# A change to a kernel

A Trainium2 kernel in raw Bass. Each change is traced through the code before it is run; then its result is given, and at the end why.

## The inputs

From the reference program:

~~~python
kernel_name = 'mk_seq_postln_d4_jaxref_r8_ac17f0'
~~~

The reference program's inputs, by name, type and shape:

~~~text
L0_attn_x: float32 [8, 256, 128]
L0_attn_ig_w: float32 [8, 16, 16]
L0_attn_ig_b: float32 [8, 16]
L0_attn_ag_w: float32 [8, 16, 16]
L0_attn_ag_b: float32 [8, 16]
L0_attn_a_param: float32 [128]
L0_ffn_wqkv: float32 [2, 128, 1536]
L0_ffn_q_scale: float32 [2, 64]
L0_ffn_k_scale: float32 [2, 64]
L0_ffn_wo: float32 [2, 512, 128]
L0_ffn_ln_g: float32 [2, 128]
L0_ffn_ln_b: float32 [2, 128]
L0_ffn_w1: float32 [2, 128, 682]
L0_ffn_b1: float32 [2, 682]
L0_ffn_w2: float32 [2, 341, 128]
L0_ffn_b2: float32 [2, 128]
L1_attn_W_in: float32 [128, 512]
L1_attn_conv_w: float32 [256, 1, 4]
L1_attn_conv_b: float32 [256]
L1_attn_W_xproj: float32 [256, 33]
L1_attn_w_dt: float32 [256]
L1_attn_b_dt: float32 [256]
L1_attn_A_log: float32 [256, 16]
L1_attn_D_param: float32 [256]
L1_attn_W_out: float32 [256, 128]
L1_ffn_w_router: float32 [128, 32]
L1_ffn_w_gate: float32 [32, 128, 128]
L1_ffn_w_up: float32 [32, 128, 128]
L1_ffn_w_down: float32 [32, 128, 128]
L2_attn_la_wqs: float32 [16, 128, 64]
L2_attn_la_wks: float32 [16, 128, 64]
L2_attn_la_wvs: float32 [16, 128, 64]
L2_attn_la_pw: float32 [1024, 128]
L2_attn_la_pb: float32 [128]
L2_attn_la_g: float32 [128]
L2_attn_la_b: float32 [128]
L2_attn_lf_w1: float32 [128, 512]
L2_attn_lf_b1: float32 [512]
L2_attn_lf_w2: float32 [512, 128]
L2_attn_lf_b2: float32 [128]
L2_attn_lf_g: float32 [128]
L2_attn_lf_b: float32 [128]
L2_attn_sa_wqs: float32 [16, 128, 64]
L2_attn_sa_wks: float32 [16, 128, 64]
L2_attn_sa_wvs: float32 [16, 128, 64]
L2_attn_sa_pw: float32 [1024, 128]
L2_attn_sa_pb: float32 [128]
L2_attn_sa_g: float32 [128]
L2_attn_sa_b: float32 [128]
L2_attn_pf_w1: float32 [128, 512]
L2_attn_pf_b1: float32 [512]
L2_attn_pf_w2: float32 [512, 128]
L2_attn_pf_b2: float32 [128]
L2_attn_pf_g: float32 [128]
L2_attn_pf_b: float32 [128]
L2_ffn_router_w: float32 [8, 128]
L2_ffn_rg: float32 [8, 128, 512]
L2_ffn_ru: float32 [8, 128, 512]
L2_ffn_rd: float32 [8, 512, 128]
L2_ffn_sg: float32 [128, 1024]
L2_ffn_su: float32 [128, 1024]
L2_ffn_sd: float32 [1024, 128]
L3_attn_w_qkv: float32 [128, 384]
L3_attn_w_o: float32 [128, 128]
L3_attn_log_xi: float32 [16]
L3_ffn_weight: float32 [128, 128]
L3_ffn_alpha: float32 [1]
L3_ffn_bias: float32 [128]
~~~

## The kernel

This version passes the check below. Parts that the changes do not touch are left out, as marked.

~~~python
from collections import namedtuple
from contextlib import ExitStack
import numpy as np
import concourse.bass as bass
from concourse import mybir
F32 = mybir.dt.float32
I32 = mybir.dt.int32
BF16 = mybir.dt.bfloat16
ALU = mybir.AluOpType
ACT = mybir.ActivationFunctionType
AX = mybir.AxisListType
P = 128
B, L, D = 8, 256, 128
T = B * L
NT = T // P
TPB = L // P
# ... lines 17 to 22 left out
HCH = [(0, 128), (128, 128), (256, HID - 256)]
# ... lines 24 to 28 left out
SLOTS = E1 * C1
# ... lines 30 to 35 left out
        self.sem, self.per = sem, per
    def at(self, i, c):
        return i * self.per + c + 1
def settle(eng, s):
    eng.sem_inc(s.settled.sem, 1)
class Shared:
    pass
def open_stage(nc, pool, spec):
    signals = {}
    engines = (nc.sync, nc.scalar, nc.vector, nc.gpsimd)
    for k, (sem, word) in enumerate(zip(pool, spec.split(), strict=False)):
        name, per = word.split(":")
        engines[k % len(engines)].sem_inc(sem, 1)
        signals[name] = Signal(sem, int(per))
    assert len(signals) == len(spec.split())
    nc.all_engine_barrier()
    return group(**signals)
# ... lines 53 to 87 left out
    at, off = {}, 0
    for n, a in tables().items():
        at[n] = (off, a.shape[1])
        off += a.shape[1]
    return at, off
NORM = "settled:0 y_ready:1 stats:1 agg:1 var_eps:1 rstd:1 xn_ready:1 xnT_ready:1 x_updated:1 kept:1"
def norm_dve(dve, s, n, i, y, turned=True):
    norm_stats(dve, s, n, i, y)
    norm_apply(dve, s, n, i, y, turned)
# ... lines 97 to 100 left out
        last = dve.bn_stats(n.st[:, t, :], y[:, t, :])
# ... lines 102 to 106 left out
        last = dve.bn_aggr(n.mv[:, t, :], n.st[:, t, :])
# ... lines 108 to 115 left out
        last = dve.tensor_scalar(n.xn[:, t, :], y[:, t, :], n.mv[:, t, 0:1], n.rstd[:, t:t + 1],
                                 ALU.subtract, ALU.mult)
    last.then_inc(s.xn_ready.sem, 1)
def norm_pool(pool, s, n, i):
    norm_rstd(pool, s, n, i)
    if n.keep:
        pool.wait_ge(s.xn_ready.sem, s.xn_ready.at(i, 1))
        settle(pool, s)
        pool.tensor_copy(n.x_tok[:, bass.ds(i * L, L)], n.xn[:, :, :].rearrange("p t d -> p (t d)"))\
            .then_inc(s.kept.sem, 1)
# ... lines 126 to 131 left out
def norm_pe(pe, s, n, i, psT):
    pe.wait_ge(s.xn_ready.sem, s.xn_ready.at(i, 1))
    for t in range(TPB):
        last = pe.transpose(psT[:, t * P:(t + 1) * P], n.xn[:, t, :], n.ident)
    last.then_inc(s.xnT_ready.sem, 1)
def norm_act(act, s, i, psT, dst, scale=1.0, bias=0.0):
    act.wait_ge(s.xnT_ready.sem, s.xnT_ready.at(i, 1))
    settle(act, s)
    act.activation(dst, psT, ACT.Identity, scale=scale, bias=bias).then_inc(s.x_updated.sem, 1)
def norm_buffers(ctx, nc, net, keep=False, in_psum=True):
    sb = lambda name, shape: ctx.enter_context(nc.sbuf_tensor(net.name(name), shape, F32))
    return group(st=sb("n_st", [P, TPB, 6]), mv=sb("n_mv", [P, TPB, 2]), ve=sb("n_ve", [P, TPB]),
                           rstd=sb("n_rstd", [P, TPB]), xn=sb("n_xn", [P, TPB, D]), neghalf=net.neghalf, eps=net.eps,
                           ident=net.tab("ident"), x_tok=net.x_tok, keep=keep, in_psum=in_psum)
# ... lines 146 to 153 left out
def stage_load(nc, net, io):
    s = open_stage(nc, net.pool, "xT_ps:4 xT_done:4 zero:1 in16:1 const:1 blocks0:1")
    with nc.Block() as block:
        @block.sync
        def _(sp):
# ... lines 159 to 166 left out
            H, W = io["L0_attn_ig_w"].shape[0:2]
# ... lines 168 to 196 left out
def stage_recurrence(nc, net, io):
    with ExitStack() as ctx:
        sb = lambda name, shape: ctx.enter_context(nc.sbuf_tensor(net.name(name), shape, F32))
        gx, ga, a, m, p = (sb(n, [P, T]) for n in ("gx", "ga", "a_shift", "mult", "prefix"))
        first, later = sb("first", [P, T]), sb("later", [P, T])
# ... lines 202 to 209 left out
        H, W = io["L0_attn_ig_w"].shape[0:2]
# ... lines 211 to 326 left out
def stage_local_attention(nc, net, io, l, src, dst):
    with ExitStack() as ctx:
        sb = lambda name, shape: ctx.enter_context(nc.sbuf_tensor(net.name(name), shape, F32))
        sb16 = lambda name, shape: ctx.enter_context(nc.sbuf_tensor(net.name(name), shape, BF16))
        CH, HF, HB = INNER // P, LDH // 2, LH // 2
        VW = LDH + 1
        hT = sb("hT", [P, 2, L])
        qsb, rope = sb("scales", [P, 2, LDH]), sb("rope", [P, TPB, 4, LDH])
        sq, rc, rs = (sb(n, [P, 2, INNER]) for n in ("squares", "rot_cos", "rot_sin"))
# ... lines 336 to 349 left out
        bank, ident = [b[:, :] for b in net.bank], net.tab("ident")
        X, M, S, O = bank[0:2], bank[2:4], bank[4:6], bank[6:8]
# ... lines 352 to 355 left out
        tok = lambda t: slice(t * P, (t + 1) * P)
# ... lines 357 to 661 left out
                def normalise(i, r):
                    of = [O[t][:, 0:HB * VW].rearrange("p (h d) -> p h d", d=VW) for t in range(TPB)]
                    for t in range(TPB):
                        dve.wait_ge(s.mixed.sem, s.mixed.at(i, 2 * r + t + 1))
                        dve.reciprocal(inv[:, 2 * r + t, :], of[t][:, :, LDH]).then_inc(s.row_inv.sem, 1)
                        if r == 0 and t == 0:
                            dve.wait_ge(s.oT_ps.sem, s.oT_ps.at(i, 0))
                        dve.wait_ge(s.row_inv.sem, s.row_inv.at(i, 2 * r + t + 1))
                        half = o[:, t, r * HB * LDH:(r + 1) * HB * LDH]
                        dve.tensor_tensor(heads(half), of[t][:, :, 0:LDH], inv[:, 2 * r + t, :].unsqueeze(2).to_broadcast([P, HB, LDH]), ALU.mult)\
                            .then_inc(s.o_ready.sem, 1)
# ... lines 673 to 709 left out
        sb = lambda name, shape: ctx.enter_context(nc.sbuf_tensor(net.name(name), shape, F32))
        n, nf = norm_buffers(ctx, nc, net), norm_buffers(ctx, nc, net)
        hT, hn, z, z1 = sb("hT", [P, L]), sb("hn", [P, T]), sb("z", [P, L]), sb("z1", [P, L])
        gate, u = sb("gate", [P, len(HCH), L]), sb("u", [P, len(HCH), L])
# ... lines 714 to 716 left out
        ident, sm = net.tab("ident"), net.small
# ... lines 718 to 819 left out
        sb = lambda name, shape: ctx.enter_context(nc.sbuf_tensor(net.name(name), shape, F32))
# ... lines 821 to 867 left out
def stage_scan(nc, net, io, xc, sz):
    with ExitStack() as ctx:
        sb = lambda name, shape, dt=F32: ctx.enter_context(nc.sbuf_tensor(net.name(name), shape, dt))
        R = 4
        G = 512
# ... lines 873 to 875 left out
        xs, dt_row = sb("xs", [P, L]), sb("dt_row", [1, 2, G])
# ... lines 877 to 890 left out
        bank, ident = net.bank, net.tab("ident")
        row = lambda k: slice(2 * NS * k, 2 * NS * (k + 1))
        pick = lambda k: sel[:, k:k + 1].to_broadcast([P, P])
        flat = lambda ap: ap.rearrange("p c t -> p (c t)")
        both = lambda ap: ap.unsqueeze(1).to_broadcast([P, 2, L])
# ... lines 896 to 902 left out
        with nc.Block() as block:
# ... lines 904 to 1001 left out
            def _(act):
# ... lines 1003 to 1030 left out
                for n_done, func, scale, bias in ((0, ACT.Exp, -1.0, 0.0), (groups, ACT.Ln, 1.0, 1.0)):
                    for g in range(groups):
                        of = delta[:, :, group_of(g)]
# ... lines 1034 to 1064 left out
            def _(dve):
# ... lines 1066 to 1122 left out
                def gate(i):
# ... lines 1124 to 1162 left out
def slots_of(dve, link, b, pre, hot, index, trash, capacity, scatter, gather, accepted):
# ... lines 1164 to 1169 left out
    link(dve.tensor_copy(gather, b.kept))
    link(dve.tensor_tensor(b.slot, b.slot, trash, ALU.subtract))
    link(dve.tensor_tensor(b.slot, b.slot, accepted, ALU.mult))
    link(dve.tensor_tensor(b.slot, b.slot, trash, ALU.add))
    link(dve.tensor_copy(scatter, b.slot))
# ... lines 1175 to 1181 stand in the diff
        scatter, gather = sb("scatter", [P, NT], I32), sb("gather", [P, NT], I32)
        KT = SLOTS // P
# ... lines 1184 to 1197 stand in the diff
                if j >= 2:
                    pe.wait_ge(s.y_sb.sem, s.y_sb.at(0, j - 1))
                for k in range(4):
                    e = 4 * j + k
                    last = pe.matmul(bank[4 + j % 2][0:C1, k * P:(k + 1) * P], hid[:, j % 2, k * C1:(k + 1) * C1], net.moe_w[2][:, e, :], start=True, stop=True)
                last.then_inc(s.y_ps.sem, 1)
            @block.tensor
            def _(pe):
# ... lines 1206 to 1210 left out
                flat = hot[:, :, :].rearrange("p t e -> p (t e)")
# ... lines 1212 to 1221 left out
                for j in range(STEPS):
                    for w, ps, done in ((net.moe_w[0], 0, s.g_ps), (net.moe_w[1], 2, s.u_ps)):
                        if j == 0:
                            pe.wait_ge(s.rowsT.sem, s.rowsT.at(0, 5))
                        if j >= 2:
                            pe.wait_ge(s.hid.sem, s.hid.at(0, j - 1))
                        for k in range(4):
                            e = 4 * j + k
                            last = pe.matmul(bank[ps + j % 2][:, k * C1:(k + 1) * C1], w[:, e, :], rowsT[:, e * C1:(e + 1) * C1], start=True, stop=True)
                        last.then_inc(done.sem, 1)
# ... lines 1232 to 1240 stand in the diff
            @block.scalar
            def _(act):
                act.wait_ge(s.shifted.sem, s.shifted.at(0, 1))
                act.activation(prob[:, :, :], prob[:, :, :], ACT.Exp).then_inc(s.exp.sem, 1)
                for g in range(KT // 4):
                    act.wait_ge(s.rowsT_ps.sem, s.rowsT_ps.at(0, g + 1))
                    act.activation(rowsT[:, g * 512:(g + 1) * 512], bank[g][:, :], ACT.Copy).then_inc(s.rowsT.sem, 1)
                for j in range(STEPS):
                    act.wait_ge(s.g_ps.sem, s.g_ps.at(0, j + 1))
                    if j >= 2:
                        act.wait_ge(s.hid.sem, s.hid.at(0, j - 1))
                    act.activation(act_g[:, j % 2, :], bank[j % 2][:, 0:4 * C1], ACT.Silu).then_inc(s.silu.sem, 1)
# ... lines 1253 to 1260 stand in the diff
                def link(ins):
                    count[0] += 1
                    ins.then_inc(s.v.sem, 1)
                    dve.wait_ge(s.v.sem, s.v.at(0, count[0]))
                dve.wait_ge(s.logits.sem, s.logits.at(0, 1))
# ... lines 1266 to 1276 left out
                slots_of(dve, link, b, pre[:, :, :], hot[:, :, :], index[:, :], net.tab("trash")[:, 0:NT], C1,
                         scatter[:, :], gather[:, :], acc[:, :])
                link(dve.tensor_tensor(gate[:, :], gate[:, :], acc[:, :], ALU.mult))
                dve.nop().then_inc(s.slots.sem, 1)
                for j in range(STEPS):
                    dve.wait_ge(s.silu.sem, s.silu.at(0, j + 1))
                    dve.wait_ge(s.u_ps.sem, s.u_ps.at(0, j + 1))
# ... lines 1284 to 1298 stand in the diff
                pool.wait_ge(net.zeroed, net.zero_ready)
                for t in range(NT):
                    pool.indirect_dma_start(net.slots[0], bass.IndirectOffsetOnAxis(ap=scatter[:, t:t + 1], axis=0),
                                            net.x_tok[:, t * P:(t + 1) * P], None).then_inc(moved, 16)
# ... lines 1303 to 1311 stand in the diff
                    for to, of, done in net.loads2:
                        sp.dma_start(to, of).then_inc(done, 16)
                sp.wait_ge(moved, 16 * NT)
                sp.dma_start(rows[:, :, :], net.slots[0][0:SLOTS, :].rearrange("(k p) d -> p k d", p=P)).then_inc(net.rows_in, 16)
                sp.wait_ge(s.y_sb.sem, s.y_sb.at(0, STEPS))
                sp.dma_start(net.slots_out[0].rearrange("(e c) d -> c e d", c=C1), y[0:C1, :, :]).then_inc(stored, 16)
    close_stage(nc, net.pool)
def stage_mha(nc, net, w, mask, src, dst, load=()):
    with ExitStack() as ctx:
        sb = lambda name, shape: ctx.enter_context(nc.sbuf_tensor(net.name(name), shape, F32))
        K = 4
# ... lines 1323 to 1330 left out
        xs, x_tok = sb("xs", [P, K, P]), sb("x_rows", [P, 2, D])
        S, A = sb("prob", [P, AH, NL]), sb("probT", [P, 2, HW])
        top, tot, inv = sb("top", [P, AH]), sb("total", [P, AH]), sb("inv", [P, AH])
        st, mv, ve, rstd, xn = sb("st", [P, 6]), sb("mv", [P, 2, 2]), sb("ve", [P, 2]), sb("rstd", [P, 2]), sb("xn", [P, 2, D])
# ... lines 1335 to 1337 left out
        bank, ident = net.bank, net.tab("ident")
# ... lines 1339 to 1351 left out
        with nc.Block() as block:
# ... lines 1353 to 1366 left out
            def _(pe):
# ... lines 1368 to 1375 left out
                part = lambda j, h: turned[row(h), (8 * j + h // 2) * P:(8 * j + h // 2 + 1) * P]
# ... lines 1377 to 1389 left out
                def ring(i, k, first, last):
                    for n, what, m, g in items(k, first, last):
                        to = bank[n % 2]
# ... lines 1393 to 1436 left out
            def _(act):
# ... lines 1438 to 1447 left out
                def ring(i, here):
                    for n, what, m, g in here:
                        act.wait_ge(s.ring_ps.sem, s.ring_ps.at(i, n + 1))
                        if what == "n":
                            settle(act, s)
                            act.activation(dst[:, bass.ds(i * K * P + m * P, P)], bank[n % 2][:, 0:P], ACT.Identity,
                                           scale=w.g[:, :], bias=w.b[:, :]).then_inc(s.ring.sem, 1)
# ... lines 1455 to 1528 left out
def stage_relu_mlp(nc, net, w, x, final, order, order_to):
    with ExitStack() as ctx:
        sb = lambda name, shape: ctx.enter_context(nc.sbuf_tensor(net.name(name), shape, F32))
        n, nf = norm_buffers(ctx, nc, net), norm_buffers(ctx, nc, net, keep=True)
        C = DI // P
        xs, x0, z, hid = sb("xs", [P, L]), sb("x0", [P, L]), sb("z", [P, L]), sb("hid", [P, C, L])
        s = open_stage(nc, net.pool, f"xs_ready:1 x0_ready:1 h_ps:{C} hid:{C} " + NORM + " " + prefixed("f_", NORM))
        f = part(s, "f_")
        bank, ident = net.bank, net.tab("ident")
# ... lines 1538 to 1613 left out
                    if behind:
                        norm_apply(dve, f, nf, i - 1, tiles(z_bank))
                skewed(dve, turn, final)
    close_stage(nc, net.pool)
# ... lines 1618 to 1624 stand in the diff
        scatter, gather = sb("scatter", [P, 2, NT], I32), sb("gather", [P, 2, NT], I32)
        sq = sb("square", [P, D])
        KT = SLOTS // P
        rows, rowsT = sb("rows", [P, KT, D]), sb("rowsT", [P, SLOTS])
        FC = IR // P
        act_g, hid = sb("act_g", [P, 2, C2]), sb("hid", [P, 2, FC, C2])
# ... lines 1631 to 1651 stand in the diff
                pe.wait_ge(s.hid.sem, s.hid.at(0, FC * (e + 1)))
                if e >= 1:
                    pe.wait_ge(s.y_sb.sem, s.y_sb.at(0, e))
                for m, (at, w) in enumerate(MS):
# ... lines 1656 to 1659 left out
            def _(pe):
                pe.wait_ge(net.ld_w3, net.w3_ready)
                for t in range(NT):
                    last = pe.matmul(bank[0][:, t * E2:(t + 1) * E2], net.xT[:, t * P:(t + 1) * P], net.router2[:, :], start=True, stop=True)
                last.then_inc(s.logits.sem, 1)
                pe.wait_ge(s.hot.sem, s.hot.at(0, 1))
# ... lines 1666 to 1689 stand in the diff
                    last.then_inc(s.rowsT_ps.sem, 1)
                pe.wait_ge(s.rowsT.sem, s.rowsT.at(0, 5))
                for e in range(E2):
                    x = rowsT[:, e * C2:(e + 1) * C2]
                    for c in range(FC):
                        j = FC * e + c
                        for w, ps, done in ((rg, 0, s.g_ps), (ru, 2, s.u_ps)):
                            if j >= 2:
                                pe.wait_ge(s.hid.sem, s.hid.at(0, j - 1))
                            pe.matmul(bank[ps + j % 2][:, 0:C2], w[:, e, c * P:(c + 1) * P], x, start=True, stop=True).then_inc(done.sem, 1)
                    if e >= 1:
# ... lines 1701 to 1710 stand in the diff
                    act.wait_ge(stored[e % 2], 16 * 2 * (e // 2))
                act.activation(y[:, e % 2, 0:2, :], bank[4][:, 0:2 * P].rearrange("p (k d) -> p k d", d=D), ACT.Copy)
                act.activation(y[0:C2 - 2 * P, e % 2, 2, :], bank[4][0:C2 - 2 * P, 2 * P:3 * P], ACT.Copy).then_inc(s.y_sb.sem, 1)
            @block.scalar
            def _(act):
                for t in range(NT):
                    act.activation(sq[:, :], net.x_tok[:, t * P:(t + 1) * P], ACT.Square, accum_out=ms[:, t:t + 1]).then_inc(s.squares.sem, 1)
# ... lines 1718 to 1737 stand in the diff
                for e in range(E2):
                    for c in range(FC):
                        j = FC * e + c
                        act.wait_ge(s.g_ps.sem, s.g_ps.at(0, j + 1))
                        if j >= 2:
                            act.wait_ge(s.hid.sem, s.hid.at(0, j - 1))
                        act.activation(act_g[:, j % 2, :], bank[j % 2][:, 0:C2], ACT.Silu).then_inc(s.silu.sem, 1)
# ... lines 1745 to 1753 stand in the diff
                def link(ins):
                    count[0] += 1
                    ins.then_inc(s.v.sem, 1)
                    dve.wait_ge(s.v.sem, s.v.at(0, count[0]))
                dve.wait_ge(s.squares.sem, s.squares.at(0, NT))
# ... lines 1759 to 1775 left out
                dve.wait_ge(s.counts.sem, s.counts.at(0, 1))
                running_count(dve, link, net, pre, b3(1), b3(2), E2)
                b = group(tmp=eq[:, :, :], pos=pos[:, :], slot=slot[:, :], kept=kept[:, :])
                for k, (hot, index, acc, p) in enumerate(((hot1, i1, acc1, p1), (hot2, i2, acc2, p2))):
                    slots_of(dve, link, b, pre[:, :, :], hot[:, :, :], index[:, :], net.tab("trash")[:, k * NT:(k + 1) * NT], C2,
# ... lines 1781 to 1794 stand in the diff
                        j = FC * e + c
                        dve.wait_ge(s.silu.sem, s.silu.at(0, j + 1))
                        dve.wait_ge(s.u_ps.sem, s.u_ps.at(0, j + 1))
# ... lines 1798 to 1837 stand in the diff
                sp.dma_start(rows[:, :, :], net.slots[1][0:SLOTS, :].rearrange("(k p) d -> p k d", p=P)).then_inc(net.rows_in, 16)
                for e in range(E2):
                    sp.wait_ge(s.y_sb.sem, s.y_sb.at(0, e + 1))
                    at = e * C2
                    sp.dma_start(net.slots_out[1][at:at + 2 * P, :].rearrange("(k p) d -> p k d", p=P), y[:, e % 2, 0:2, :]).then_inc(stored[e % 2], 16)
                    sp.dma_start(net.slots_out[1][at + 2 * P:at + C2, :], y[0:C2 - 2 * P, e % 2, 2, :]).then_inc(stored[e % 2], 16)
    close_stage(nc, net.pool)
def stage_decayed_attention(nc, net, io):
    with ExitStack() as ctx:
        sb = lambda name, shape: ctx.enter_context(nc.sbuf_tensor(net.name(name), shape, F32))
        sb16 = lambda name, shape: ctx.enter_context(nc.sbuf_tensor(net.name(name), shape, BF16))
        n = norm_buffers(ctx, nc, net)
        W, CH, HR = 32, RH // HPG, RDH // 2
        SPAN = L + P
        xs, x_old = sb("xs", [P, L]), sb("x_old", [P, L])
# ... lines 1853 to 1868 left out
        bank, ident = [b[:, :] for b in net.bank], net.tab("ident")
        S, M, X = bank[0:4], bank[4:6], bank[6:8]
        y_bank, xnT_bank = X[0][:, 0:L], X[0][:, L:2 * L]
        row = lambda y: slice(W * y, W * (y + 1))
        tok = lambda t: slice(t * P, (t + 1) * P)
# ... lines 1874 to 1886 left out
        with nc.Block() as block:
# ... lines 1888 to 1891 left out
            def _(pool):
# ... lines 1893 to 1900 left out
                def cast(i, p):
                    pool.wait_ge(s.scored.sem, s.scored.at(i, 0))
                    for m, (which, t) in enumerate(TURN):
                        to, of = (k16, kT[p]) if which == "k" else (q16, qT[p])
# ... lines 1905 to 1928 left out
            def _(pe):
# ... lines 1930 to 1944 left out
                def highest(i, u):
                    to = M[u % 2]
# ... lines 1947 to 1967 left out
                def shifted(i, p, c):
# ... lines 1969 to 2078 left out
            def _(act):
# ... lines 2080 to 2092 left out
                def copy_qk(i, p, m):
                    which, t = TURN[m]
                    act.wait_ge(s.turned.sem, s.turned.at(i, m + 1))
                    to = kT[p] if which == "k" else qT[p]
# ... lines 2097 to 2100 left out
                def exp(i, c):
# ... lines 2102 to 2142 left out
            def _(dve):
# ... lines 2144 to 2172 left out
                def highest(i, u):
                    dve.wait_ge(s.scored.sem, s.scored.at(i, u + 1))
                    if u < HPG:
                        to, count = top[:, 0, u, :], CH
# ... lines 2177 to 2187 left out
                def normalise(i):
                    of = [X[t].rearrange("p (h d) -> p h d", d=W) for t in range(TPB)]
                    for t in range(TPB):
                        dve.wait_ge(s.o_ps.sem, s.o_ps.at(i, t + 1))
                        dve.reciprocal(inv[:, t, :], of[t][:, :, RDH]).then_inc(s.row_inv.sem, 1)
                    dve.wait_ge(s.oT_ps.sem, s.oT_ps.at(i, 0))
                    for t in range(TPB):
                        dve.wait_ge(s.row_inv.sem, s.row_inv.at(i, t + 1))
                        dve.tensor_tensor(o[:, t, :].rearrange("p (h d) -> p h d", d=RDH), of[t][:, :, 0:RDH],
                                          inv[:, t, :].unsqueeze(2).to_broadcast([P, RH, RDH]), ALU.mult).then_inc(s.o_ready.sem, 1)
# ... lines 2198 to 2228 left out
        sb = lambda name, shape: ctx.enter_context(nc.sbuf_tensor(net.name(name), shape, F32))
        n = norm_buffers(ctx, nc, net, keep=True)
        w, pos, neg, mag, wT = (sb(k, [P, P]) for k in ("weight", "above", "below", "magnitude", "ternaryT"))
        xs = sb("xs", [P, 2, L])
        part_sum, delta, mdelta, alpha, bias = sb("abs_sum", [P, 1]), sb("delta", [P, 1]), sb("minus_delta", [P, 1]), sb("alpha", [P, 1]), sb("bias", [1, D])
        s = open_stage(nc, net.pool, "mag:1 v:8 mean_ps:1 tern:1 wT_ps:1 wT:1 xs_ready:1 " + NORM)
        bank, ident = net.bank, net.tab("ident")
# ... lines 2236 to 2310 left out
    at, width = table_layout()
    with ExitStack() as ctx:
        sb = lambda name, shape: ctx.enter_context(nc.sbuf_tensor(name, shape, F32))
        net = Shared()
        net.count = 0
        def name(base):
            net.count += 1
            return f"{base}_{net.count}"
        net.name = name
        net.tabs = sb("tabs", [P, width])
        net.tab = lambda n: net.tabs[:, at[n][0]:at[n][0] + at[n][1]]
        net.xT, net.x_tok = sb("xT", [P, T]), sb("x_tok", [P, T])
        net.neghalf, net.eps = sb("neghalf", [P, 64]), sb("eps", [P, 64])
        net.ident16, net.lmask16, net.cmask16 = (ctx.enter_context(nc.sbuf_tensor(k, [P, w], BF16)) for k, w in (
            ("ident16", P), ("lmask16", L + P), ("cmask16", L + P)))
        net.pick16 = ctx.enter_context(nc.sbuf_tensor("pick16", [P, PART], BF16))
        net.bank = [ctx.enter_context(nc.psum_tensor(f"bank{k}", [P, 512], F32)) for k in range(8)]
        sem = lambda name: ctx.enter_context(nc.semaphore(name))
        net.ld_x, net.ld_w, net.ld_moe, net.ld_a, net.out_done = (sem(n) for n in ("ld_x", "ld_w", "ld_moe", "ld_a", "out_done"))
        net.pool = [sem(f"stage_signal_{k}") for k in range(60)]
        net.loads_sp, net.loads_moe = [], []
        net.ld_s, net.ld_s_count = sem("ld_s"), 0
        net.xw = sb("x_work", [P, T])
# ... lines 2334 to 2343 left out
        net.small = lambda key, l: small[key, l][:, :]
        net.w_in, net.w_out, net.w_xproj = sb("w_in", [P, 2 * DIN]), sb("w_out", [P, 2, D]), sb("w_xproj", [P, 2, XP])
        net.conv_w, net.conv_b, net.w_dt = sb("conv_w", [P, 2, NCONV]), sb("conv_b", [P, 2]), sb("w_dt", [1, DIN])
        net.b_dt, net.a_log, net.d_par = sb("b_dt", [P, 2]), sb("a_log", [P, 2, NS]), sb("d_par", [P, 2])
# ... lines 2348 to 2354 left out
        net.w_router = sb("w_router", [P, E1])
        net.loads_sp.append((net.w_router[:, :], io["L1_ffn_w_router"]))
        net.moe_w = [sb(f"moe_w{k}", [P, E1, P]) for k in range(3)]
        net.loads_moe = [(net.moe_w[k][:, :, :], io[nm].rearrange("e h f -> h e f"))
                         for k, nm in enumerate(("L1_ffn_w_gate", "L1_ffn_w_up", "L1_ffn_w_down"))]
        net.moved, net.stored, net.fetched, net.rows_in, net.zeroed = (sem(k) for k in ("moved", "stored", "fetched", "rows_in", "zeroed"))
        net.slots = [nc.dram_tensor(f"slots{k}", [SLOTS + (k + 1) * T, D], F32, kind="Internal").ap() for k in range(2)]
        net.slots_out = [nc.dram_tensor(f"slots_out{k}", [SLOTS, D], F32, kind="Internal").ap() for k in range(2)]
        net.zero = sb("zero", [P, 512])
        net.loads2, net.loads3 = [], []
# ... lines 2365 to 2472 left out
~~~

## The check

Each version is built for the chip and then run in the instruction-level simulator with its race detector on. The run must end, and the outputs must be finite and agree with the reference within bounds. A version can fail by a data race, a semaphore race, a deadlock, NaN or inf, wrong values, a read of memory that it has not written, or a refusal by the build. The simulator fills memory that was never written with NaN and refuses most reads of bytes that still belong to an earlier tile. The race detector takes semaphore waits and drains, with what follows from them, as order. Queue order serves between TensorE's matmuls and transposes, except in the row-tile case below; on another engine it does not order a compute instruction's write after an earlier compute instruction's read, whatever the distance. It also counts as data races, when nothing orders them, two engines on one PSUM bank and 32-partition quadrant, reads included; two matmuls from different row tiles of one tiling mode into one bank and quadrant; and two Pool instructions in which different Q7 cores both read or both write the same 16 partitions, the cores being counted from each operand's start partition. A wait on an engine's compute instruction covers its earlier compute instructions. Most reads of SBUF or PSUM bytes last written under another tensor's name are refused, padding included.

## Change 1, to the kernel above

~~~diff
--- before.py
+++ after.py
@@ -1175,7 +1175,6 @@
 def stage_switch_experts(nc, net, io):
     with ExitStack() as ctx:
         sb = lambda name, shape, dt=F32: ctx.enter_context(nc.sbuf_tensor(net.name(name), shape, dt))
-        n = norm_buffers(ctx, nc, net, in_psum=False)
         prob, eq, hot, pre = (sb(k, [P, NT, E1]) for k in ("prob", "equal", "hot", "pre"))
         top, tot, inv, gate, index, acc, pos, slot, kept = (sb(k, [P, NT]) for k in (
             "top", "total", "inv", "gate", "index", "accepted", "pos", "slot", "kept"))
@@ -1184,14 +1183,18 @@
         rows, rowsT = sb("rows", [P, KT, D]), sb("rowsT", [P, SLOTS])
         act_g, hid = sb("act_g", [P, 2, 4 * C1]), sb("hid", [P, 2, 4 * C1])
         y, yg = sb("y", [P, E1, D]), sb("y_token", [P, NT, D])
+        st, mv, root, rstd = sb("n_st", [P, NT, 6]), sb("n_mv", [P, NT, 2]), sb("n_root", [P, NT]), sb("n_rstd", [P, NT])
+        xn = sb("n_xn", [P, 2, TPB, D])
         STEPS = E1 // 4
         s = open_stage(nc, net.pool, f"v:80 logits:1 shifted:1 exp:1 hot:1 counts:1 slots:1 rowsT_ps:5 rowsT:5 g_ps:{STEPS} u_ps:{STEPS} "
-                       f"silu:{STEPS} hid:{STEPS} y_ps:{STEPS} y_sb:{STEPS} combined:{NT + 1} " + NORM)
+                       f"silu:{STEPS} hid:{STEPS} y_ps:{STEPS} y_sb:{STEPS} doubled:4 combined:{NT} stats:{NT} agg:{B} root:{B} rstd:{B} "
+                       f"xn_ready:{B} xnT_ready:{B} x_updated:{B}")
+        arrived = net.pool[-B:]
         bank = net.bank
         b3 = lambda k: bank[k][:, :].rearrange("p (t e) -> p t e", e=E1)
         wide = lambda ap: ap.unsqueeze(2).to_broadcast([P, NT, E1])
         iota = net.tab("iota32").unsqueeze(1).to_broadcast([P, NT, E1])
-        moved, stored, fetched = net.moved, net.stored, net.fetched
+        moved, stored = net.moved, net.stored
         with nc.Block() as block:
             def down(pe, j):
                 pe.wait_ge(s.hid.sem, s.hid.at(0, j + 1))
@@ -1232,9 +1235,13 @@
                     if j >= 1:
                         down(pe, j - 1)
                 down(pe, STEPS - 1)
-                with pe.Fori(0, B) as i:
-                    pe.wait_ge(s.x_updated.sem, s.x_updated.at(i, 0))
-                    norm_pe(pe, s, n, i, bank[6][:, 0:L])
+                for i in range(B):
+                    pe.wait_ge(s.xn_ready.sem, s.xn_ready.at(0, i + 1))
+                    if i >= 2:
+                        pe.wait_ge(s.x_updated.sem, s.x_updated.at(0, i - 1))
+                    for t in range(TPB):
+                        last = pe.transpose(bank[6 + i % 2][:, t * P:(t + 1) * P], xn[:, i % 2, t, :], net.tab("ident"))
+                    last.then_inc(s.xnT_ready.sem, 1)
             def copy_y(act, j):
                 act.wait_ge(s.y_ps.sem, s.y_ps.at(0, j + 1))
                 act.activation(y[0:C1, 4 * j:4 * j + 4, :], bank[4 + j % 2][0:C1, :].rearrange("p (k d) -> p k d", d=D), ACT.Copy).then_inc(s.y_sb.sem, 1)
@@ -1253,8 +1260,18 @@
                     if j >= 1:
                         copy_y(act, j - 1)
                 copy_y(act, STEPS - 1)
-                with act.Fori(0, B) as i:
-                    norm_act(act, s, i, bank[6][:, 0:L], net.xT[:, bass.ds(i * L, L)])
+                for g in range(4):
+                    of = net.x_tok[:, g * 512:(g + 1) * 512]
+                    act.activation(of, of, ACT.Copy, scale=2.0).then_inc(s.doubled.sem, 1)
+                def deviation(i):
+                    act.wait_ge(s.agg.sem, s.agg.at(0, i + 1))
+                    act.activation(root[:, TPB * i:TPB * (i + 1)], mv[:, TPB * i:TPB * (i + 1), 1], ACT.Sqrt, bias=net.eps[:, 0:1]).then_inc(s.root.sem, 1)
+                deviation(0)
+                for i in range(B):
+                    if i + 1 < B:
+                        deviation(i + 1)
+                    act.wait_ge(s.xnT_ready.sem, s.xnT_ready.at(0, i + 1))
+                    act.activation(net.xT[:, i * L:(i + 1) * L], bank[6 + i % 2][:, 0:L], ACT.Identity).then_inc(s.x_updated.sem, 1)
             @block.vector
             def _(dve):
                 count = [0]
@@ -1284,15 +1301,36 @@
                     if j >= 2:
                         dve.wait_ge(s.y_ps.sem, s.y_ps.at(0, j - 1))
                     dve.tensor_tensor(hid[:, j % 2, :], act_g[:, j % 2, :], bank[2 + j % 2][:, 0:4 * C1], ALU.mult).then_inc(s.hid.sem, 1)
-                dve.wait_ge(fetched, 16 * NT)
-                for t in range(NT):
-                    dve.tensor_scalar(yg[:, t, :], yg[:, t, :], gate[:, t:t + 1], None, ALU.mult).then_inc(s.combined.sem, 1)
-                dve.wait_ge(s.combined.sem, s.combined.at(0, NT))
-                flat = yg[:, :, :].rearrange("p t d -> p (t d)")
-                dve.scalar_tensor_tensor(flat, net.x_tok[:, :], 2.0, flat, ALU.mult, ALU.add).then_inc(s.combined.sem, 1)
-                dve.wait_ge(s.combined.sem, s.combined.at(0, NT + 1))
-                with dve.Fori(0, B) as i:
-                    norm_dve(dve, s, n, i, yg[:, bass.ds(TPB * i, TPB), :])
+                def combine(i):
+                    dve.wait_ge(arrived[i], 16 * TPB)
+                    dve.wait_ge(s.doubled.sem, s.doubled.at(0, i // 2 + 1))
+                    for t in range(TPB * i, TPB * (i + 1)):
+                        dve.scalar_tensor_tensor(yg[:, t, :], yg[:, t, :], gate[:, t:t + 1], net.x_tok[:, t * P:(t + 1) * P], ALU.mult, ALU.add)\
+                            .then_inc(s.combined.sem, 1)
+                def statistics(i):
+                    for t in range(TPB * i, TPB * (i + 1)):
+                        dve.wait_ge(s.combined.sem, s.combined.at(0, t + 1))
+                        dve.bn_stats(st[:, t, :], yg[:, t, :]).then_inc(s.stats.sem, 1)
+                    for t in range(TPB * i, TPB * (i + 1)):
+                        dve.wait_ge(s.stats.sem, s.stats.at(0, t + 1))
+                        last = dve.bn_aggr(mv[:, t, :], st[:, t, :])
+                    last.then_inc(s.agg.sem, 1)
+                def normalise(i):
+                    of = slice(TPB * i, TPB * (i + 1))
+                    dve.wait_ge(s.root.sem, s.root.at(0, i + 1))
+                    dve.reciprocal(rstd[:, of], root[:, of]).then_inc(s.rstd.sem, 1)
+                    dve.wait_ge(s.rstd.sem, s.rstd.at(0, i + 1))
+                    if i >= 2:
+                        dve.wait_ge(s.xnT_ready.sem, s.xnT_ready.at(0, i - 1))
+                    for t in range(TPB * i, TPB * (i + 1)):
+                        last = dve.tensor_scalar(xn[:, i % 2, t % TPB, :], yg[:, t, :], mv[:, t, 0:1], rstd[:, t:t + 1], ALU.subtract, ALU.mult)
+                    last.then_inc(s.xn_ready.sem, 1)
+                for i in range(B):
+                    combine(i)
+                    if i >= 1:
+                        normalise(i - 1)
+                    statistics(i)
+                normalise(B - 1)
             @block.gpsimd
             def _(pool):
                 pool.wait_ge(s.slots.sem, s.slots.at(0, 1))
@@ -1303,9 +1341,7 @@
                 pool.wait_ge(stored, 16)
                 for t in range(NT):
                     pool.indirect_dma_start(yg[:, t, :], None, net.slots_out[0],
-                                            bass.IndirectOffsetOnAxis(ap=gather[:, t:t + 1], axis=0)).then_inc(fetched, 16)
-                with pool.Fori(0, B) as i:
-                    norm_pool(pool, s, n, i)
+                                            bass.IndirectOffsetOnAxis(ap=gather[:, t:t + 1], axis=0)).then_inc(arrived[t // TPB], 16)
             @block.sync
             def _(sp):
                 with nc.allow_non_contiguous_dma(reason="biases, one to a partition"):
@@ -1618,7 +1654,7 @@
 def stage_top2_experts(nc, net, io):
     with ExitStack() as ctx:
         sb = lambda name, shape, dt=F32: ctx.enter_context(nc.sbuf_tensor(net.name(name), shape, dt))
-        n = norm_buffers(ctx, nc, net, in_psum=False)
+        st, mv, root, rstd = sb("n_st", [P, NT, 6]), sb("n_mv", [P, NT, 2]), sb("n_root", [P, NT]), sb("n_rstd", [P, NT])
         prob, rest, eq, hot1, hot2, pre = (sb(k, [P, NT, E2]) for k in ("prob", "rest", "equal", "hot1", "hot2", "pre"))
         (top, tot, inv, p1, p2, i1, i2, acc1, acc2, pos, slot, kept, ms, rms) = (sb(k, [P, NT]) for k in (
             "top", "total", "inv", "p1", "p2", "index1", "index2", "acc1", "acc2", "pos", "slot", "kept", "mean_sq", "rms"))
@@ -1631,21 +1667,22 @@
         yg1, yg2 = sb("y_first", [P, NT, D]), sb("y_second", [P, NT, D])
         y = sb("y", [P, 2, 3, D])
         SC = IS // P
-        sgate, shid = sb("shared_gate", [P, 2, L]), sb("shared_hid", [P, SC, L])
-        xs, z = sb("xs", [P, L]), sb("z", [P, TPB, D])
+        sgate, shid = sb("shared_gate", [P, 2, L]), sb("shared_hid", [P, 2, SC, L])
         shared = sb("shared", [P, NT, D])
-        parts = ((0, B // 2), (B // 2, B))
+        HALF, EARLY = B // 2, B - 1
         MS = [(0, P), (P, P), (2 * P, C2 - 2 * P)]
-        s = open_stage(nc, net.pool, f"v:120 logits:1 squares:{NT} mean:1 rms:1 shifted:1 exp:1 hot:1 counts:1 slots:1 rowsT_ps:5 rowsT:5 "
+        s = open_stage(nc, net.pool, f"v:120 logits:1 squares:{NT} mean:1 rms:1 shifted:1 exp:1 hot:1 counts:1 slots:2 rowsT_ps:5 rowsT:5 "
                        f"g_ps:{E2 * FC} u_ps:{E2 * FC} silu:{E2 * FC} hid:{E2 * FC} y_ps:{E2} y_sb:{E2} "
-                       f"xs_ready:1 sg_ps:{SC} su_ps:{SC} s_silu:{SC} s_hid:{SC} shared_ps:1 shared:1 z_ready:1 " + NORM)
+                       f"sg_ps:{SC} su_ps:{SC} s_silu:{SC} s_hid:{SC} shared_ps:1 shared:1 first:{NT} both:{NT} stats:{NT} agg:{B} root:2 rstd:2 "
+                       f"xn_ready:{B} xnT_ready:{B} x_updated:{B}")
+        arrived = net.pool[-B:]
         bank = net.bank
         b3 = lambda k: bank[k][:, 0:NT * E2].rearrange("p (t e) -> p t e", e=E2)
         wide = lambda ap: ap.unsqueeze(2).to_broadcast([P, NT, E2])
         iota = net.tab("iota32")[:, 0:E2].unsqueeze(1).to_broadcast([P, NT, E2])
         rg, ru = (net.moe_w[k][:, :, :].rearrange("p e f -> p (e f)").rearrange("p (e i) -> p e i", e=E2) for k in range(2))
         rd = net.moe_w[2][:, :, :].rearrange("p (e c) d -> p e c d", e=E2)
-        moved, stored, fetched = net.moved2, net.stored2, net.fetched2
+        moved, stored = net.moved2, net.stored2
         with nc.Block() as block:
             gate_bank, up_bank = (lambda c: bank[3 + c % 2]), (lambda c: bank[5 + c % 2])
             def down(pe, e):
@@ -1666,24 +1703,27 @@
                 flat = eq[:, :, :].rearrange("p t e -> p (t e)")
                 pe.matmul(bank[1][:, 0:NT * E2], net.tab("tri"), flat, start=True, stop=True)
                 pe.matmul(bank[2][:, 0:NT * E2], net.tab("ones"), flat, start=True, stop=True).then_inc(s.counts.sem, 1)
-                def shared_expert(part):
-                    with pe.Fori(*parts[part]) as i:
-                        pe.wait_ge(s.xs_ready.sem, s.xs_ready.at(i, 1))
+                def shared_down(i):
+                    pe.wait_ge(s.s_hid.sem, s.s_hid.at(i, SC))
+                    pe.wait_ge(s.shared.sem, s.shared.at(i, 0))
+                    for t in range(TPB):
+                        tok = slice(t * P, (t + 1) * P)
+                        for c in range(SC):
+                            pe.matmul(bank[7][:, tok], shid[:, i % 2, c, tok], net.sd[:, c, :], start=(c == 0), stop=False)
+                        last = pe.matmul(bank[7][:, tok], net.xT[:, i * L + t * P:i * L + (t + 1) * P], net.tab("ident"), start=False, stop=True)
+                    last.then_inc(s.shared_ps.sem, 1)
+                def shared_expert(first, end):
+                    for i in range(first, end):
                         for c in range(SC):
                             pe.wait_ge(s.s_hid.sem, s.s_hid.at(i, max(0, c - 1)))
                             for w, to, done in ((net.sg, gate_bank(c), s.sg_ps), (net.su, up_bank(c), s.su_ps)):
-                                pe.matmul(to[:, 0:L], w[:, c * P:(c + 1) * P], xs[:, :], start=True, stop=True).then_inc(done.sem, 1)
-                        pe.wait_ge(s.s_hid.sem, s.s_hid.at(i, SC))
-                        pe.wait_ge(s.shared.sem, s.shared.at(i, 0))
-                        for t in range(TPB):
-                            tok = slice(t * P, (t + 1) * P)
-                            for c in range(SC):
-                                pe.matmul(bank[7][:, tok], shid[:, c, tok], net.sd[:, c, :], start=(c == 0), stop=False)
-                            last = pe.matmul(bank[7][:, tok], xs[:, tok], net.tab("ident"), start=False, stop=True)
-                        last.then_inc(s.shared_ps.sem, 1)
-                shared_expert(0)
+                                pe.matmul(to[:, 0:L], w[:, c * P:(c + 1) * P], net.xT[:, i * L:(i + 1) * L], start=True, stop=True).then_inc(done.sem, 1)
+                            if c == 1 and i > first:
+                                shared_down(i - 1)
+                    shared_down(end - 1)
+                shared_expert(0, HALF)
                 pe.wait_ge(net.rows_in, 32)
-                pe.wait_ge(s.slots.sem, s.slots.at(0, 1))
+                pe.wait_ge(s.slots.sem, s.slots.at(0, 2))
                 for g in range(KT // 4):
                     for k in range(4):
                         last = pe.transpose(bank[g][:, k * P:(k + 1) * P], rows[:, 4 * g + k, :], net.tab("ident"))
@@ -1701,10 +1741,14 @@
                         down(pe, e - 1)
                 down(pe, E2 - 1)
                 pe.wait_ge(s.y_sb.sem, s.y_sb.at(0, E2))
-                shared_expert(1)
-                with pe.Fori(0, B) as i:
-                    pe.wait_ge(s.x_updated.sem, s.x_updated.at(i, 0))
-                    norm_pe(pe, s, n, i, bank[1][:, 0:L])
+                shared_expert(HALF, B)
+                for i in range(B):
+                    pe.wait_ge(s.xn_ready.sem, s.xn_ready.at(0, i + 1))
+                    if i >= 2:
+                        pe.wait_ge(s.x_updated.sem, s.x_updated.at(0, i - 1))
+                    for t in range(TPB):
+                        last = pe.transpose(bank[1 + i % 2][:, t * P:(t + 1) * P], yg2[:, TPB * i + t, :], net.tab("ident"))
+                    last.then_inc(s.xnT_ready.sem, 1)
             def copy_y(act, e):
                 act.wait_ge(s.y_ps.sem, s.y_ps.at(0, e + 1))
                 if e >= 2:
@@ -1718,20 +1762,27 @@
                     act.wait_ge(s.squares.sem, s.squares.at(0, t + 1))
                 act.wait_ge(s.shifted.sem, s.shifted.at(0, 1))
                 act.activation(prob[:, :, :], prob[:, :, :], ACT.Exp).then_inc(s.exp.sem, 1)
-                def shared_expert(part):
-                    with act.Fori(*parts[part]) as i:
-                        act.wait_ge(s.shared_ps.sem, s.shared_ps.at(i, 0))
-                        settle(act, s)
-                        act.activation(xs[:, :], net.xT[:, bass.ds(i * L, L)], ACT.Copy).then_inc(s.xs_ready.sem, 1)
+                def keep_shared(i):
+                    act.wait_ge(s.shared_ps.sem, s.shared_ps.at(i, 1))
+                    act.activation(shared[:, TPB * i:TPB * (i + 1), :], bank[7][:, 0:L].rearrange("p (t d) -> p t d", d=D), ACT.Copy)\
+                        .then_inc(s.shared.sem, 1)
+                def shared_expert(first, end):
+                    for i in range(first, end):
                         for c in range(SC):
                             act.wait_ge(s.sg_ps.sem, s.sg_ps.at(i, c + 1))
                             act.wait_ge(s.s_hid.sem, s.s_hid.at(i, max(0, c - 1)))
                             act.activation(sgate[:, c % 2, :], gate_bank(c)[:, 0:L], ACT.Silu).then_inc(s.s_silu.sem, 1)
-                        act.wait_ge(s.shared_ps.sem, s.shared_ps.at(i, 1))
-                        settle(act, s)
-                        act.activation(shared[:, bass.ds(TPB * i, TPB), :], bank[7][:, 0:L].rearrange("p (t d) -> p t d", d=D), ACT.Copy)\
-                            .then_inc(s.shared.sem, 1)
-                shared_expert(0)
+                            if c == 1 and i > first:
+                                keep_shared(i - 1)
+                def deviation(k, first, end):
+                    act.wait_ge(s.agg.sem, s.agg.at(0, end))
+                    of = slice(TPB * first, TPB * end)
+                    act.activation(root[:, of], mv[:, of, 1], ACT.Sqrt, bias=net.eps[:, 0:1]).then_inc(s.root.sem, 1)
+                def update(i):
+                    act.wait_ge(s.xnT_ready.sem, s.xnT_ready.at(0, i + 1))
+                    act.activation(net.xT[:, i * L:(i + 1) * L], bank[1 + i % 2][:, 0:L], ACT.Identity).then_inc(s.x_updated.sem, 1)
+                shared_expert(0, HALF)
+                keep_shared(HALF - 1)
                 for g in range(KT // 4):
                     act.wait_ge(s.rowsT_ps.sem, s.rowsT_ps.at(0, g + 1))
                     act.activation(rowsT[:, g * 512:(g + 1) * 512], bank[g][:, :], ACT.Copy).then_inc(s.rowsT.sem, 1)
@@ -1745,9 +1796,13 @@
                     if e >= 1:
                         copy_y(act, e - 1)
                 copy_y(act, E2 - 1)
-                shared_expert(1)
-                with act.Fori(0, B) as i:
-                    norm_act(act, s, i, bank[1][:, 0:L], net.xT[:, bass.ds(i * L, L)])
+                shared_expert(HALF, B)
+                deviation(0, 0, EARLY)
+                keep_shared(B - 1)
+                update(0)
+                deviation(1, EARLY, B)
+                for i in range(1, B):
+                    update(i)
             @block.vector
             def _(dve):
                 count = [0]
@@ -1781,14 +1836,15 @@
                              scatter[:, k, :], gather[:, k, :], acc[:, :])
                     link(dve.tensor_tensor(p[:, :], p[:, :], inv[:, :], ALU.mult))
                     link(dve.tensor_tensor(p[:, :], p[:, :], acc[:, :], ALU.mult))
-                dve.nop().then_inc(s.slots.sem, 1)
+                    dve.nop().then_inc(s.slots.sem, 1)
                 def shared_batch(i):
                     for c in range(SC):
                         dve.wait_ge(s.s_silu.sem, s.s_silu.at(i, c + 1))
                         dve.wait_ge(s.su_ps.sem, s.su_ps.at(i, c + 1))
-                        dve.wait_ge(s.shared_ps.sem, s.shared_ps.at(i, 0))
-                        dve.tensor_tensor(shid[:, c, :], sgate[:, c % 2, :], up_bank(c)[:, 0:L], ALU.mult).then_inc(s.s_hid.sem, 1)
-                with dve.Fori(*parts[0]) as i:
+                        if i >= 2:
+                            dve.wait_ge(s.shared_ps.sem, s.shared_ps.at(i - 1, 0))
+                        dve.tensor_tensor(shid[:, i % 2, c, :], sgate[:, c % 2, :], up_bank(c)[:, 0:L], ALU.mult).then_inc(s.s_hid.sem, 1)
+                for i in range(HALF):
                     shared_batch(i)
                 for e in range(E2):
                     for c in range(FC):
@@ -1798,40 +1854,66 @@
                         if e >= 2:
                             dve.wait_ge(s.y_ps.sem, s.y_ps.at(0, e - 1))
                         dve.tensor_tensor(hid[:, e % 2, c, :], act_g[:, j % 2, :], bank[2 + j % 2][:, 0:C2], ALU.mult).then_inc(s.hid.sem, 1)
-                with dve.Fori(parts[1][0], B - 1) as i:
-                    shared_batch(i)
-                dve.wait_ge(fetched, 16 * 2 * NT)
-                wide_d = lambda ap: ap.unsqueeze(2).to_broadcast([P, NT, D])
-                link(dve.tensor_tensor(yg1[:, :, :], yg1[:, :, :], wide_d(p1[:, :]), ALU.mult))
-                link(dve.tensor_tensor(yg2[:, :, :], yg2[:, :, :], wide_d(p2[:, :]), ALU.mult))
-                link(dve.tensor_tensor(yg1[:, :, :], yg1[:, :, :], yg2[:, :, :], ALU.add))
-                shared_batch(B - 1)
-                dve.wait_ge(s.shared.sem, s.shared.at(B - 1, 1))
-                with dve.Fori(0, B) as i:
-                    dve.wait_ge(s.xn_ready.sem, s.xn_ready.at(i, 0))
-                    dve.tensor_tensor(z[:, :, :], shared[:, bass.ds(TPB * i, TPB), :], yg1[:, bass.ds(TPB * i, TPB), :], ALU.add)\
-                        .then_inc(s.z_ready.sem, 1)
-                    dve.wait_ge(s.z_ready.sem, s.z_ready.at(i, 1))
-                    settle(dve, s)
-                    norm_dve(dve, s, n, i, z[:, :, :])
+                def combine(i):
+                    dve.wait_ge(arrived[i], 32 * TPB)
+                    dve.wait_ge(s.shared.sem, s.shared.at(i, 1))
+                    for t in range(TPB * i, TPB * (i + 1)):
+                        dve.scalar_tensor_tensor(yg1[:, t, :], yg1[:, t, :], p1[:, t:t + 1], shared[:, t, :], ALU.mult, ALU.add).then_inc(s.first.sem, 1)
+                    for t in range(TPB * i, TPB * (i + 1)):
+                        dve.wait_ge(s.first.sem, s.first.at(0, t + 1))
+                        dve.scalar_tensor_tensor(yg1[:, t, :], yg2[:, t, :], p2[:, t:t + 1], yg1[:, t, :], ALU.mult, ALU.add).then_inc(s.both.sem, 1)
+                    for t in range(TPB * i, TPB * (i + 1)):
+                        dve.wait_ge(s.both.sem, s.both.at(0, t + 1))
+                        dve.bn_stats(st[:, t, :], yg1[:, t, :]).then_inc(s.stats.sem, 1)
+                    for t in range(TPB * i, TPB * (i + 1)):
+                        dve.wait_ge(s.stats.sem, s.stats.at(0, t + 1))
+                        last = dve.bn_aggr(mv[:, t, :], st[:, t, :])
+                    last.then_inc(s.agg.sem, 1)
+                def inverse(k, first, end):
+                    of = slice(TPB * first, TPB * end)
+                    dve.wait_ge(s.root.sem, s.root.at(0, k + 1))
+                    dve.reciprocal(rstd[:, of], root[:, of]).then_inc(s.rstd.sem, 1)
+                    dve.wait_ge(s.rstd.sem, s.rstd.at(0, k + 1))
+                def normalise(i):
+                    for t in range(TPB * i, TPB * (i + 1)):
+                        last = dve.tensor_scalar(yg2[:, t, :], yg1[:, t, :], mv[:, t, 0:1], rstd[:, t:t + 1], ALU.subtract, ALU.mult)
+                    last.then_inc(s.xn_ready.sem, 1)
+                shared_batch(HALF)
+                combine(0)
+                shared_batch(HALF + 1)
+                combine(1)
+                combine(2)
+                shared_batch(HALF + 2)
+                combine(3)
+                combine(4)
+                shared_batch(HALF + 3)
+                combine(5)
+                combine(6)
+                inverse(0, 0, EARLY)
+                for i in range(4):
+                    normalise(i)
+                combine(B - 1)
+                for i in range(4, EARLY):
+                    normalise(i)
+                inverse(1, EARLY, B)
+                normalise(B - 1)
             @block.gpsimd
             def _(pool):
                 pool.wait_ge(s.mean.sem, s.mean.at(0, 1))
                 pool.tensor_tensor(rms[:, :], ms[:, :], net.neghalf[:, 0:NT], ALU.pow).then_inc(s.rms.sem, 1)
-                pool.wait_ge(s.slots.sem, s.slots.at(0, 1))
                 pool.wait_ge(net.zeroed, net.zero_ready)
                 for k in range(2):
+                    pool.wait_ge(s.slots.sem, s.slots.at(0, k + 1))
                     for t in range(NT):
                         pool.indirect_dma_start(net.slots[1], bass.IndirectOffsetOnAxis(ap=scatter[:, k, t:t + 1], axis=0),
                                                 net.x_tok[:, t * P:(t + 1) * P], None).then_inc(moved, 16)
                 for half in stored:
                     pool.wait_ge(half, 16 * 2 * E2 // 2)
-                for k, to in enumerate((yg1, yg2)):
-                    for t in range(NT):
-                        pool.indirect_dma_start(to[:, t, :], None, net.slots_out[1],
-                                                bass.IndirectOffsetOnAxis(ap=gather[:, k, t:t + 1], axis=0)).then_inc(fetched, 16)
-                with pool.Fori(0, B) as i:
-                    norm_pool(pool, s, n, i)
+                for i in range(B):
+                    for k, to in enumerate((yg1, yg2)):
+                        for t in range(TPB * i, TPB * (i + 1)):
+                            pool.indirect_dma_start(to[:, t, :], None, net.slots_out[1],
+                                                    bass.IndirectOffsetOnAxis(ap=gather[:, k, t:t + 1], axis=0)).then_inc(arrived[i], 16)
             @block.sync
             def _(sp):
                 sp.wait_ge(moved, 16 * 2 * NT)
~~~

### Trace

1. Hunks in order.
 - Switch buffers: `n` is dropped. `st`, `mv`, `root`, `rstd` and `xn [P,2,TPB,D]` are added. The signal list is new, and `arrived = net.pool[-B:]`.
 - Switch PE: the Fori becomes an unrolled transpose loop on banks 6 and 7.
 - Switch ACT: `x_tok` is doubled in place; `deviation` and the `xT` update are added.
 - Switch DVE: `combine`, `statistics`, `normalise`.
 - Switch Pool: gathers count on `arrived[t // TPB]`; `norm_pool` goes.
 - Top2 buffers: `xs` and `z` go, `shid` gets two halves, `slots:2`.
 - Top2 PE: `shared_down` is delayed by one batch and reads `xT` directly; transposes of `yg2` go to banks 1 and 2.
 - Top2 ACT: `keep_shared`, `deviation`, `update`.
 - Top2 DVE: a nop per k, then `combine`/`inverse`/`normalise` interleaved with `shared_batch`.
 - Top2 Pool: scatter per k, gathers by batch.

2. Semaphore supply. The switch list has 24 names and top2 has 33. `arrived` is entries 52 to 59 of 60, so nothing overlaps. `open_stage` adds 1 only to named signals, so `arrived` has no offset, and the waits `16 * TPB` = 32 and `32 * TPB` = 64 use none. Switch: two DMAs of 16 per batch. Top2: two k times two tiles, 64. Both waits are for the full count, which is what the Trainium skill's DMA page asks for. Does `arrived` restart at 0 in top2? `close_stage(nc, net.pool)` receives the whole pool; its body is left out.

3. Doubling `x_tok`, `act.activation(of, of, ACT.Copy, scale=2.0)`. Could the scatter DMAs still be reading it? SP waits `moved, 16 * NT` before loading `rows`, and the PE transposes of `rows` feed `rowsT_ps`, which ACT waits for before `rowsT`; the PE wait on `rows_in` is in a left-out stretch. Given that, the reads are over. The arithmetic gate*y + 2x is the old one. The switch stage never refreshed `x_tok` (keep was False), so a later read of it was already stale; relu_mlp and the last stage have keep=True.

4. Switch `combine(i)`. i=0 waits doubled.at(0,1)=2, columns 0-511, tiles 0-3; i=1 uses the same; i=7 waits 5 for g=3, tiles 12-15. Right. `yg` arrives under its own name through the gathers. `gate` was closed by `link`.

5. Switch statistics. `bn_stats` waits `combined` t+1 and `bn_aggr` waits `stats` t+1. ACT waits agg.at(0,i+1)=i+2, and `normalise` waits `root`, which covers `mv`. `reciprocal` is awaited through `rstd` before use. `xn[:, i % 2]`: for i=2, xnT_ready.at(0,1)=2 means transposes of batch 0 are done; for i=7, value 7 means 0..5 done, the last user of that half being 5. Write after read is closed.

6. Deadlock there? ACT i=0: deviation(0) needs agg 1 from statistics(0); deviation(1) needs statistics(1), which follows normalise(0), needing root 1, already given. At i=3, deviation(4) needs normalise(3), which needs transposes of batch 1, which need no x_updated; at i=5, transposes of 3 need update(1), already issued. At i=6, deviation(7) needs normalise(6), transposes of 4, update(2). No cycle. Banks 6/7: batch 2 waits x_updated.at(0,1)=2, update(0) read. PE and ACT alternate per bank.

7. ACT writes `xT`. Its earlier reader is the router matmul, earlier on PE than the transposes awaited. Closed by `xnT_ready`.

8. Legality. `mv[:, of, 1]` is a strided SBUF read and the bias is a [P,1] AP. The scalar operands `gate[:, t:t+1]`, `p1[:, t:t+1]` are [P,1] fp32. All operands start at partition 0. sqrt followed by reciprocal is the route the Trainium skill's ScalarE page recommends in place of Rsqrt.

9. Top2 routing. The nop sits after links that each wait, so scatter[:, k] has landed by then. Pool waits slots.at(0,1) then at(0,2); k=1 writes other bytes of `scatter`. PE now waits 2 before overwriting banks 0-4.

10. Shared expert, PE against DVE. At c=0, PE waits all hids of earlier batches, so banks 3-6 are free; c=2 waits c=0's hid. `shid[i % 2]`: DVE i=2 waits shared_ps.at(1,0)=2, one down done (batch 0), the last reader of half 0. i=7 waits 7, downs 0..5. Is down(i-2) always issued before batch i needs it? It is issued in PE batch i-1 after c=1, whose only wait is on hid of an earlier chunk. For i=5, down(3) follows the first half's loop. Closed, given SC of at least 2; IS is not printed.

11. Bank 7. down(i) waits shared.at(i,0)=i+1, that is keeps 0..i-1. ACT keep(i-1) at c=1 of batch i waits shared_ps i downs. PE issues that down after its c=1 matmuls, and both silus precede the keep on ACT, so nothing circles. keep(3) precedes the rowsT copies. Each token half finishes before the next `start=True` in the bank, so the cleared bits harm nothing.

12. Top2 DVE interleave. combine(0..2) need keeps from the first half. combine(4), after batch 6, needs keep(4), issued in ACT batch 5. combine(6), after batch 7, needs keep(6), issued at batch 7's c=1, and down(6), likewise. combine(7) needs keep(7): ACT does deviation(0) first, needing agg of seven batches, all before combine(7). DVE's inverse(0) then gets root 1. No cycle.

13. Top2 tail. update(0) needs normalise(0), before combine(7) on DVE; deviation(1) needs agg 8; combine(7) waits for nothing later on ACT than keep(7). Transposes of 2 need update(0), of 3 need update(1), after deviation(1). Order is sound.

14. Same-engine hazards: `first` guards yg1, `both` guards yg1 and the read of `yg2` before normalise overwrites `yg2`. The queue alone would not order that write; the wait on `both` does.

15. Banks 1/2: last readers are ACT's expert silu and DVE's hid products, both covered before `xn_ready`. `xT` is written by update only after every shared matmul, PE starting and completing matmuls in order.

16. Space: switch grows by about 1.6 KB a partition; top2 gains SC KiB for `shid` and loses about 2.4 KB. The total cannot be formed; the growth is small. The removed `settled` signal has no printed user left in these stages.

17. No fault was found. The riskiest access is the overwrite of `yg2` and `shid` halves; `both` and `shared_ps.at(i - 1, 0)` close them. Residual doubt lies in `close_stage` and the left-out lines. The forecast is a pass.

Verdict before the run: it passes the check (chance of passing: 85 in 100).

### Result

The version failed with a semaphore race.

~~~text
SemaphoreRace: Pool (I-14253) drains, which waits for semaphore $157 stage_signal_52 to reach 96, the software DGE's count for the DMAs it queued on it, but the semaphore is at 64 after being decremented or cleared without a dma_reset: on hardware Pool is still waiting (dma_reset the semaphore before clearing it).
~~~

## Trying a fix

The message sets a software DGE count of 96 against a value of 64 on `stage_signal_52`, and says that the semaphore was decremented or cleared without a dma_reset. That semaphore is `arrived[0]`, since `net.pool[-B:]` takes entries 52 to 59 of 60. The switch stage queues TPB = 2 gathers of 16 on it, 32 in all. The top2 stage queues four, another 64. The DGE count runs on to 96, while the value began again at 0, most likely in `close_stage(nc, net.pool)`. Both lines `arrived = net.pool[-B:]` set this off; step 2 left the question open. The same holds for all eight entries. The repair tried here supplies arrival semaphores that no stage clears, as `moved` and `fetched` were. Eight new ones outside the pool serve both stages, and the top2 wait becomes 32 + 64 = 96, or `48 * TPB`. Shrinking the pool instead could starve a stage whose signal list is not printed.

~~~diff
--- before.py
+++ after.py
@@ -1190,5 +1190,5 @@
                        f"silu:{STEPS} hid:{STEPS} y_ps:{STEPS} y_sb:{STEPS} doubled:4 combined:{NT} stats:{NT} agg:{B} root:{B} rstd:{B} "
                        f"xn_ready:{B} xnT_ready:{B} x_updated:{B}")
-        arrived = net.pool[-B:]
+        arrived = net.arrived
         bank = net.bank
         b3 = lambda k: bank[k][:, :].rearrange("p (t e) -> p t e", e=E1)
@@ -1676,5 +1676,5 @@
                        f"sg_ps:{SC} su_ps:{SC} s_silu:{SC} s_hid:{SC} shared_ps:1 shared:1 first:{NT} both:{NT} stats:{NT} agg:{B} root:2 rstd:2 "
                        f"xn_ready:{B} xnT_ready:{B} x_updated:{B}")
-        arrived = net.pool[-B:]
+        arrived = net.arrived
         bank = net.bank
         b3 = lambda k: bank[k][:, 0:NT * E2].rearrange("p (t e) -> p t e", e=E2)
@@ -1856,5 +1856,5 @@
                         dve.tensor_tensor(hid[:, e % 2, c, :], act_g[:, j % 2, :], bank[2 + j % 2][:, 0:C2], ALU.mult).then_inc(s.hid.sem, 1)
                 def combine(i):
-                    dve.wait_ge(arrived[i], 32 * TPB)
+                    dve.wait_ge(arrived[i], 48 * TPB)
                     dve.wait_ge(s.shared.sem, s.shared.at(i, 1))
                     for t in range(TPB * i, TPB * (i + 1)):
@@ -2441,4 +2441,5 @@
                          for k, nm in enumerate(("L1_ffn_w_gate", "L1_ffn_w_up", "L1_ffn_w_down"))]
         net.moved, net.stored, net.fetched, net.rows_in, net.zeroed = (sem(k) for k in ("moved", "stored", "fetched", "rows_in", "zeroed"))
+        net.arrived = [sem(f"arrived_{k}") for k in range(B)]
         net.slots = [nc.dram_tensor(f"slots{k}", [SLOTS + (k + 1) * T, D], F32, kind="Internal").ap() for k in range(2)]
         net.slots_out = [nc.dram_tensor(f"slots_out{k}", [SLOTS, D], F32, kind="Internal").ap() for k in range(2)]
~~~

Outside the pool, each arrival semaphore rises to 32 in the switch stage and to 96 in top2, so its value and the DGE count agree at every drain. The switch wait for 32 and the top2 wait for 96 both ask for every increment queued so far. Eight more semaphores must fit in the 256 on the core, of which some are reserved; number 157 for pool entry 52 suggests room. The main risk is a later fault in the reordered top2 tail that this error hid. Chance of passing: 83 in 100.

The patched version passed the check.

The run confirms that arrival semaphores outside `net.pool`, with the top2 wait raised to 96, remove the race. It does not show which line cleared the pool: `close_stage` was a guess at left-out lines, as was taking `moved` and `fetched` as never cleared. The patched version was not run on a chip. The patch cures the fault and keeps every overlap of the change, at the price of eight more semaphores; no hunk was tested alone.

## Why change 1 failed

The message gives the deciding rule: Pool's drain waits for the software DGE's total on a semaphore, and a plain clear does not reset that total. Before the change the gathers counted on `net.fetched`, which is printed outside the stage pool, and on `net.fetched2`, whose definition is left out. By the message, Pool would still be waiting on hardware, a hang (not run). The Trainium skill's DMA page asks for a dedicated semaphore that is 0 at first DMA use.

The trace in hindsight. Step 2 went wrong. It asked "Does `arrived` restart at 0 in top2?", noted that `close_stage(nc, net.pool)` receives the whole pool, and stopped there. It checked only the compute waits of 32 and 64. Those are right for a semaphore that restarts; the running count of Pool's own DMAs was never formed.

The printed code showed the difference. The removed lines used `net.moved, net.stored, net.fetched` in one stage and `net.moved2, net.stored2, net.fetched2` in the other, and `net.fetched` is printed as a semaphore of its own, outside the stage pool. Separate semaphores per stage are not required: the patched version shares `net.arrived` between the stages and passes: its semaphores are outside the stage pool, so they keep their count, and the top2 wait includes what the switch stage left on them. Step 17 looked for the risk in `yg2` and `shid`, and left `close_stage` as a residual doubt.

Step 8 also misreports the ScalarE page: it gives the reciprocal first and then the Sqrt ACTIVATE, while the code takes Sqrt and then `dve.reciprocal`. That has no part in this failure.

To carry over. When a change moves Pool-issued DMA completions onto a semaphore that is cleared and reused between stages, add up the DMA increments over all stages and compare them with what the semaphore holds after a clear. By the message, a dma_reset of the semaphore before the clear is the other way out; it was not tried here. DMA semaphores kept outside the stage pool in the old code are a sign that this matters.
